# A change to a kernel

A Trainium2 kernel in raw Bass. Each change is traced through the code before it is run; then its result is given, and at the end why.

## The inputs

The reference program's inputs, by name, type and shape:

~~~text
x: float32 [1250, 768]
src: int32 [41250]
dst: int32 [41250]
L0_gnn_W: float32 [768, 768]
L0_gnn_b: float32 [768]
L1_gnn_W1: float32 [768, 1024]
L1_gnn_a_src1: float32 [4, 256]
L1_gnn_a_dst1: float32 [4, 256]
L1_gnn_b1: float32 [1024]
L1_gnn_g1: float32 [1024]
L1_gnn_be1: float32 [1024]
L1_gnn_Wr1: float32 [768, 1024]
L1_gnn_br1: float32 [1024]
L1_gnn_W2: float32 [1024, 768]
L1_gnn_a_src2: float32 [1, 768]
L1_gnn_a_dst2: float32 [1, 768]
L1_gnn_b2: float32 [768]
L1_gnn_g2: float32 [768]
L1_gnn_be2: float32 [768]
L1_gnn_Wr2: float32 [1024, 768]
L1_gnn_br2: float32 [768]
~~~

## The kernel

This version passes the check below. Parts that the changes do not touch are left out, as marked.

~~~python
from contextlib import ExitStack
import concourse.bass as bass
from concourse import mybir
P = 128
N = 1250
T = -(-N // P)
NP = T * P
LAST = N - (T - 1) * P
E = 41250
ET = -(-E // P)
D = 768
KD = D // P
H, HID = 4, 256
HC = H * HID
KH = HC // P
HS = HID + 2
XS = D + 2
WSCALE = 64.0
LN_EPS = 1e-5
SOFTMAX_EPS = 1e-16
SLOPE = 0.2
NEG_BIG = -3e38
WD = 32
NB = NP // WD
SUBS = P // WD
G = 10
GP = G // 2
ETP = -(-ET // G) * G
IOTAS = 8
TAIL = 3
G_SHIFT = 18
G_INVERSE = -(-2 ** G_SHIFT // G)
EG = -(-ET // P)
KS = 2 * NP
PAD_DST = 2000
RANGE_BIG = 1024.0
# ... lines 37 to 39 left out
PSLOTS = 5
ESLOTS = 3
E_BACK = [ESLOTS if k >= ESLOTS else T - max(j for j in range(T) if j % ESLOTS == k) + k for k in range(T)]
E_CREDIT = max(E_BACK)
EVICT_AT = 3
LN_AT, LN_STEP = 5, 7
TR_AFTER, LOW_AFTER = 3, 10
W2_AT = (17, 18, 19, 27, 28, 29, 30, 38)
WR1_AT = {5: (0,), 6: (1, 2), 7: (3,), 8: (4, 5)}
SHIFT_AT = 4
# ... lines 50 to 52 left out
KB = 1024
def gnn_program(nc, x, src, dst, W0, b0, W1, a_src1, a_dst1, b1, g1, be1, Wr1, br1,
# ... lines 55 to 57 left out
    ALU, AX, ACT = mybir.AluOpType, mybir.AxisListType, mybir.ActivationFunctionType
    ds = bass.ds
    bytes_of = {f32: 4, i32: 4, f16: 2, bf16: 2, i16: 2, u16: 2}
    with ExitStack() as ctx:
        def sem(name):
            return ctx.enter_context(nc.semaphore(name))
        ARENA = 207 * KB
        arena = ctx.enter_context(nc.sbuf_tensor("arena", [P, ARENA // 4], f32))
        psum = ctx.enter_context(nc.psum_tensor("psum", [P, 8 * 512], f32))
# ... lines 67 to 82 left out
        def small(shape, dtype, parts=P):
            nonlocal pos
            v = at(pos, shape, dtype, parts)
            n = 1
            for s in shape:
                n *= s
            pos += -(-n * bytes_of[dtype] // 4) * 4
            return v
# ... lines 91 to 94 left out
        half = small([T], f32)
        flag_i = small([1], i32)
        over = small([1], f32)
        ones_f = small([1], f32)
        deg = small([T], f32)
        deg_hi = small([T], f32)
        dinv = small([T], f32)
# ... lines 102 to 128 left out
        CT = at(20 * KB, [T, NP], u16)
        assert T * NP * 2 == 25 * KB
        assert 4 * ETP <= 16 * 10 * T and pos >= late_pos + 16 * 10 * T
        zero_h = at(125 * KB, [T * WD], f16)
# ... lines 133 to 138 left out
        xt_hi = at(95 * KB, [KD, NP], f16)
        xt_lo = at(110 * KB, [KD, NP], f16)
        w0_hi = at(186 * KB, [KD, D], f16)
        w0_lo = at(195 * KB, [KD, D], f16)
# ... lines 143 to 160 left out
        c_hi = at(45 * KB, [T, NP], f16)
        c_lo = at(70 * KB, [T, NP], f16).rearrange("p t (k n) -> p t k n", k=T)
        hs_hi = at(95 * KB, [T, D], f16)
        hs_lo = at(110 * KB, [T, D], f16)
        x_sb = at(126 * KB, [T, D], f32)
        h_sb = at(156 * KB, [T, D], f32)
# ... lines 167 to 218 left out
        def bank(i, n=512, parts=P):
            return psum[0:parts, 512 * i:512 * i + n]
        p_key, p_lo3, p_min, p_max, p_rng = bank(4, EG * P), bank(5, EG * P), bank(6, EG * P, NB), bank(7, EG * P, NB), bank(4, 2 * NB, 1)
        p_c = [bank(5, T * WD), bank(6, T * WD)]
        p_deg, p_flag = bank(7, 2 * T), psum[0:1, 512 * 7 + 32:512 * 7 + 33]
        p_neg = [psum[:, 512 * i:512 * i + NP // 2].bitcast(f16) for i in (4, 2)]
        p_out = [psum[:, 1024 * i:1024 * i + D] for i in range(2)]
# ... lines 226 to 231 left out
        x1_d = nc.dram_tensor("x1_scratch", [T, P, D], f32).ap()
        r1_d = nc.dram_tensor("r1_scratch", [T, P, HC], f32).ap()
        r2_d = nc.dram_tensor("r2_scratch", [T, P, D], f32).ap()
        neg_d = nc.dram_tensor("neg_scratch", [P, T * NP], bf16).ap()
        as_d = nc.dram_tensor("as_scratch", [8 * NP], f32).ap()
        uv_d = nc.dram_tensor("uv_scratch", [8 * NP], f32).ap()
        as2_d = nc.dram_tensor("as2_scratch", [2 * NP], f32).ap()
        uv2_d = nc.dram_tensor("uv2_scratch", [2 * NP], f32).ap()
        def everywhere(row):
            return row.rearrange("(a n) -> a n", a=1).to_broadcast([P, row.shape[0]])
        S = {n: sem(n) for n in """
            pads edges iotas ident_ok keys_prep keys_tr tile_rows ranges_f ranges_t ranges_i key_shift
            keys_ready0 keys_ready1 keys_free0 keys_free1 blk_done ct_ok blk_free
            x_in0 x_in1 x_in2 x_in3 x_in4 x_in5 x_in6 x_in7 x_in8 x_in9 x_tr xt_hi_ok xt_lo_ok h_done h_read hs_hi_ok hs_lo_ok
            w_in0 w_in1 w_in2 w_in3 w_in4 w_in5 w_hi w_lo clo_ok deg_done dinv_ok over_ok flag_done flag_ok
            neg_tr neg_ok gcn_done gcn_read gcn_var gcn_rstd x1_ok x1_out
            x1_tr x1t_hi_ok x1t_lo_ok as_ok as_tr as_rows as_dram asr0 asr1 max_ok
            xl_done xl_read xl_ones r1_done r1_read r1_sb r1_out0 r1_out1 neg_out
            uv_free uv_ok uv_tr uv_rows uv_dram uvr0 uvr1 ex_ok g_ok pf_ok p_free rsum_ok att_read
# ... lines 251 to 261 left out
            def steps_done(new=0):
                nonlocal here
                here += new
                return here + before
            def enter_loop(i, steps):
                nonlocal before
                outside = (here, before)
                before = before + i * steps
                return outside
            def leave_loop(outside, rounds, steps):
                nonlocal here, before
                assert here - outside[0] == steps, (here - outside[0], steps)
                here, before = outside[0] + rounds * steps, outside[1]
            return steps_done, enter_loop, leave_loop
        X1_ORDER = [s for i in range(T) for s in [("tr", t) for t in (2 * i, 2 * i + 1) if t < T] + [("xl", i)]]
        W_ROWS = [(W0, KD), (W1, KD), (Wr1, KD), (W2, KH), (Wr2, KH)]
        W_FIRST = [sum(k for _, k in W_ROWS[:i]) for i in range(5)]
        W_STAGE = [wst0, wst1, wstr1, wst2, wstr2]
        W_PARTS = [[[hi[:, k, :] for k in range(kn)], [lo[:, k, :] for k in range(kn)]]
                   for hi, lo, kn in ((w0_hi, w0_lo, KD), (w1_hi, w1_lo, KD), (wr1_hi, wr1_lo, KD))] + [
                       [[w2[k][:, m, :] for k in range(KH)] for m in range(2)], [wr2_hi, wr2_lo]]
        @block.sync
        def _(sp):
            full = ET - 1
            sp.wait_ge(S["pads"], 2)
            for a, b in ((src, src_i), (dst, dst_i)):
                sp.dma_start(b[:, 0:2, :], a[0:2 * P * P].rearrange("(g p e) -> p g e", g=2, p=P)).then_inc(S["edges"], 16)
                sp.dma_start(b[0:full - 2 * P, 2, :], a[2 * P * P:full * P].rearrange("(p e) -> p e", e=P)).then_inc(S["edges"], 16)
                sp.dma_start(b[full - 2 * P:full - 2 * P + 1, 2, 0:E - full * P],
                             a[full * P:E].rearrange("(p e) -> p e", p=1)).then_inc(S["edges"], 16)
            def weights(i, ks=None):
                for k in ks if ks is not None else range(W_ROWS[i][1]):
                    q = W_FIRST[i] + k
                    slots = len(W_STAGE[i])
                    before = q - (slots if k >= slots else 6)
                    if before >= 0:
                        sp.wait_ge(S["w_hi"], before + 1)
                        sp.wait_ge(S["w_lo"], before + 1)
                    sp.dma_start(W_STAGE[i][k % slots], W_ROWS[i][0][k * P:(k + 1) * P, :]).then_inc(S[f"w_in{q % 6}"], 16)
            for t in range(T):
# ... lines 302 to 318 left out
            def rows(c, h):
                sp.wait_ge(S["uv_free"], c * H + h + 1)
                for part in range(2):
                    sp.dma_start(uv_row[h % 2][part],
                                 everywhere(uv_d[(part * H + h) * NP + c * W1C:(part * H + h) * NP + (c + 1) * W1C])).then_inc(S[f"uvr{h % 2}"], 16)
# ... lines 324 to 335 left out
            def residual(t):
                if t >= 2:
                    sp.wait_ge(S["h1_ok"], t - 1)
                sp.dma_start(r_ld[t % 2], r1_d[t]).then_inc(S[f"r_in{t % 2}"], 16)
# ... lines 340 to 389 left out
        def _(pool):
# ... lines 391 to 393 left out
            pool.iota(key_io[:, 0].rearrange("p (k w) c -> p k w c", k=T), [[KS, T], [1, WD], [0, 2]], base=0,
                      channel_multiplier=0).then_inc(S["iotas"], 1)
            pool.iota(lo_io, [[1, P], [0, 2]], base=0, channel_multiplier=0).then_inc(S["iotas"], 1)
            for c in range(2):
                pool.iota(thr[:, c:c + 1], [[0, 1]], base=c * WD, channel_multiplier=WD,
                          allow_small_or_imprecise_dtypes=True).then_inc(S["iotas"], 1)
            pool.iota(t_io, [[1, EG * P]], base=0, **loose).then_inc(S["iotas"], 1)
            pool.memset(ident, 0.0).then_inc(S["ident_ok"], 1)
            pool.memset(ident_w, 0.0).then_inc(S["ident_ok"], 1)
# ... lines 403 to 406 left out
            pool.memset(x_sb[:, T - 1, :], 0.0).then_inc(S["pads"], 1)
            pool.memset(zero_h, 0.0).then_inc(S["iotas"], 1)
            pool.memset(ones_h, 1.0).then_inc(S["iotas"], 1)
            pool.memset(ones_f, 1.0).then_inc(S["iotas"], 1)
            pool.memset(half, -0.5).then_inc(S["half_ok"], 1)
            def param(name, row, slot, n=HC):
                pool.dma_start(par_rows[:, slot, 0:n], everywhere(row)).then_inc(S[name], 16)
            flat = "h c -> (h c)"
            pool.wait_ge(S["blk_done"], NB)
            param("par_b0", b0, 2, D)
            param("par_br1", br1, 3)
            param("par_a1s", a_src1.rearrange(flat), 0)
            param("par_a1d", a_dst1.rearrange(flat), 1)
            pool.wait_ge(S["half_ok"], 1)
            pool.wait_ge(S["dinv_ok"], 1)
            pool.tensor_tensor(dinv, deg, half, ALU.pow).then_inc(S["dinv_ok"], 1)
            pool.sem_inc(S["gcn_rstd"], 1)
            with pool.Fori(0, T) as t:
                pool.wait_ge(S["gcn_var"], t + 1)
                pool.wait_ge(S["gcn_rstd"], t + 1)
                pool.tensor_tensor(rstd, veps, half[:, 0:1], ALU.pow).then_inc(S["gcn_rstd"], 1)
            pool.wait_ge(S["x1_ok"], T)
            param("par_b1", b1, 2)
            pool.wait_ge(S["neg_tr"], T)
            pool.wait_ge(S["w_lo"], W_FIRST[2])
            for pair in xl_pairs:
                pool.memset(pair[:, :, :, HID:HID + 2], 1.0).then_inc(S["xl_ones"], 1)
# ... lines 434 to 439 left out
            for t in range(T):
                pool.wait_ge(S["r1_read"], t + 3)
                pool.tensor_tensor(r_st[t % 2], r_st[t % 2], par_rows[:, 3, :], ALU.add).then_inc(S["r1_sb"], 1)
                if t == 3:
                    for h in (2, 3):
# ... lines 445 to 476 left out
            def root(n, js):
                pool.wait_ge(S["ln2_var"], n + 1)
                pool.wait_ge(S["ln2_rstd"], n + 1)
                pool.tensor_tensor(rstd2[:, js], veps2[:, js], half[:, js], ALU.pow).then_inc(S["ln2_rstd"], 1)
# ... lines 481 to 487 left out
        def _(pe):
# ... lines 489 to 494 left out
            for g in range(EG):
                for m, o in enumerate((p_min, p_max)):
                    last = pe.matmul(o[:, g * P:(g + 1) * P], tmm[:, m, g:g + 1].to_broadcast([P, NB]), ident,
                                     start=True, stop=True)
            last.then_inc(S["tile_rows"], 1)
            def transposes(t):
                pe.wait_ge(S[f"x_in{t}"], 16)
                if t >= 2:
                    pe.wait_ge(S["h_read"], t - 1)
                else:
                    pe.wait_ge(S["ident_ok"], 4)
                for k in range(KD):
                    last = pe.transpose(p_out[t % 2][:, k * P:(k + 1) * P], x_sb[:, t, k * P:(k + 1) * P], ident)
                last.then_inc(S["x_tr"], 1)
            transposes(0)
            transposes(1)
            pe.wait_ge(S["ranges_f"], 1)
            for c in range(2):
                last = pe.matmul(p_rng[:, c * NB:(c + 1) * NB], span[:, c:c + 1], ident[0:NB, 0:NB], start=True, stop=True)
            last.then_inc(S["ranges_t"], 1)
            def product(o, lhs, rhs, t, kn, width, ks=None):
                for k in ks or range(kn):
                    for n, part in enumerate(lhs):
                        for m, w in enumerate(rhs[:2 - n]):
                            for a in range(0, width, 512):
                                b = min(a + 512, width)
                                ins = pe.matmul(o[:, a:b], part[:, k, ds(t * P, P)], w[:, k, a:b],
                                                start=(k == 0 and n == 0 and m == 0), stop=(k == kn - 1 and n == 1))
                return ins
            def project_nodes(t, ks):
                if 0 in ks:
                    pe.wait_ge(S["w_lo"], KD)
                    pe.wait_ge(S["xt_lo_ok"], t + 1)
                last = product(p_out[t % 2], (xt_hi, xt_lo), (w0_hi, w0_lo), t, KD, D, ks)
                if KD - 1 in ks:
                    last.then_inc(S["h_done"], 1)
            rounds = pe.alloc_register("pe_rounds")
            counts = [pe.alloc_register(f"pe_groups{i}") for i in range(2)]
            def count_block(b):
                slot = b % 2
                pe.reg_load(rounds, n_groups[0:1, b:b + 1])
                end = pe.snap(rounds, min_val=1, max_val=ETP // G)
                if b >= 2:
                    pe.wait_ge(S["blk_free"], b - 1)
                pe.matmul(p_c[slot], zero_h[:, 0:P], zero_h, start=True, stop=False)
                with pe.Fori(0, end):
                    pe.wait_ge(S[f"keys_ready{slot}"], counts[slot])
                    for i in range(G):
                        last = pe.matmul(p_c[slot], ring_lo[slot][:, i // 2, :, i % 2], ring_key[slot][:, i // 2, :, i % 2],
                                         start=False, stop=False)
                    last.then_inc(S[f"keys_free{slot}"], 1)
                    pe.reg_add(counts[slot], counts[slot], 1)
                t, row = b // SUBS, b % SUBS * WD
                pe.matmul(p_c[slot][:, t * WD:(t + 1) * WD], ident_w[0:WD, P - WD - row:2 * P - WD - row], ident_h[0:WD, 0:WD],
                          start=False, stop=True).then_inc(S["blk_done"], 1)
            def degrees(t):
                for n, made in ((0, "blk_free"), (1, "clo_ok")):
                    pe.wait_ge(S[made], t + 1 if n else (t + 1) * SUBS)
                    for k in range(T):
                        c = c_lo[:, t, k, :] if n else c_hi[:, k, t * P:(t + 1) * P]
                        last = pe.matmul(p_deg[:, n * T + t:n * T + t + 1], c, ones_h[:, 0:1], start=(k == 0), stop=(k == T - 1))
                last.then_inc(S["deg_done"], 1)
            project_nodes(0, range(KD))
            pe.wait_ge(S["ranges_i"], 1)
            pe.wait_ge(S["iotas"], IOTAS)
            for i in range(2):
                pe.sem_inc(S[f"keys_free{i}"], 1)
                pe.reg_mov(counts[i], 2)
            for t in range(T):
                for j in range(SUBS):
                    count_block(t * SUBS + j)
                    if j == 0 and t + 2 < T:
                        transposes(t + 2)
                    if t + 1 < T:
                        project_nodes(t + 1, range(j * KD // SUBS, (j + 1) * KD // SUBS))
                    if j == 2 and 1 <= t <= T - TAIL:
                        degrees(t - 1)
            for t in range(T - TAIL, T):
                degrees(t)
            pe.wait_ge(S["over_ok"], 1)
            pe.matmul(p_flag, over, ones_f, start=True, stop=True).then_inc(S["flag_done"], 1)
            pe.wait_ge(S["flag_ok"], 1)
            big = pe.alloc_register("big_counts")
            pe.reg_load(big, flag_i[0:1, 0:1])
            pe.sem_inc(S["gcn_read"], 2)
            with pe.Fori(0, T // 2) as i:
                for par in range(2):
                    t = i * 2 + par
                    pe.wait_ge(S["gcn_read"], t + 1)
                    def aggregate(counts, k, low=False):
                        for n, part in enumerate((hs_hi, hs_lo)):
                            for a, b in ((0, 512), (512, D)):
                                ins = pe.matmul(p_out[par][:, a:b], counts, part[:, k, a:b],
                                                start=(not low and k == 0 and n == 0),
                                                stop=(not low and k == T - 1 and n == 1))
                        return ins
                    for k in range(T - 1):
                        pe.wait_ge(S["hs_lo_ok"], k + 1)
                        aggregate(c_hi[:, k, ds(t * P, P)], k)
                    pe.wait_ge(S["hs_lo_ok"], T)
                    with pe.If_ne(big, 0):
                        for k in range(T):
                            aggregate(c_lo[:, ds(t, 1), k, :].rearrange("p a n -> p (a n)"), k, True)
                    aggregate(c_hi[:, T - 1, ds(t * P, P)], T - 1).then_inc(S["gcn_done"], 1)
            def masks():
                pe.wait_ge(S["gcn_read"], T + 2)
                for t in range(T):
                    if t >= 2:
                        pe.wait_ge(S["neg_ok"], t - 1)
                    for k in range(T):
                        last = pe.transpose(p_neg[t % 2][:, k * P:(k + 1) * P], c_hi[:, k, t * P:(t + 1) * P], ident_h)
                    last.then_inc(S["neg_tr"], 1)
                pe.wait_ge(S["neg_ok"], T)
            pe.wait_ge(S["gcn_read"], T + 1)
            pe.sem_inc(S["x1t_lo_ok"], 2)
            pe.sem_inc(S["xl_read"], 2)
            for what, t in X1_ORDER:
                if what == "tr":
                    pe.wait_ge(S["x1_ok"], t + 1)
                    pe.wait_ge(S["x1t_lo_ok"], t + 1)
                    for k in range(KD):
                        last = pe.transpose(p_tr[t % 2][:, k * P:(k + 1) * P], x1_sb[:, t, k * P:(k + 1) * P], ident)
                    last.then_inc(S["x1_tr"], 1)
                    if t == 1:
                        masks()
                else:
                    pe.wait_ge(S["w_lo"], W_FIRST[2])
                    pe.wait_ge(S["x1t_lo_ok"], t + 3)
                    pe.wait_ge(S["xl_read"], t + 1)
# ... lines 624 to 629 left out
            def r1_tile(t, par):
                pe.wait_ge(S["r1_read"], t + 1)
                product(p_x[par], (x1t_hi, x1t_lo), (wr1_hi, wr1_lo), t, KD, HC).then_inc(S["r1_done"], 1)
# ... lines 633 to 642 left out
            def product2(o, t, rhs):
                for k in range(KH):
                    for n, part in enumerate((h1t_hi[t], h1t_lo[t])):
                        for m, w in enumerate(rhs[:2 - n]):
                            for a, b in ((0, 512), (512, D)):
                                ins = pe.matmul(o[:, a:b], part[:, k, :], w[k][:, a:b],
                                                start=(k == 0 and n == 0 and m == 0), stop=(k == KH - 1 and n == 1))
                return ins
            def xl2_tile(t):
                pe.wait_ge(S["h1t_lo_ok"], t + 1)
                if t >= 2:
                    pe.wait_ge(S["xl2_lo_ok"], t - 1)
                product2(p_x[t % 2], t, W_PARTS[3]).then_inc(S["xl2_done"], 1)
            def h1_transposes(t):
                pe.wait_ge(S["h1_ok"], t + 1)
                if t:
                    pe.wait_ge(S["h1t_lo_ok"], t)
                for k in range(KH):
                    last = pe.transpose(p_h[:, k * P:(k + 1) * P], att[t][:, k * P:(k + 1) * P], ident)
                last.then_inc(S["h1_tr"], 1)
            def attend1(n):
                ch, k = n // T, n % T
                pe.wait_ge(S["pf_ok"], n + 1)
                for j in range(C1):
                    if k == 0 and ch:
                        pe.wait_ge(S["att_read"], (ch - 1) * C1 + j + 1)
                    last = pe.matmul(p_att[:, j, 0:HID + 1], pf[n % PSLOTS][:, j * P:(j + 1) * P],
                                     xl[ch % H][:, k, 0:HID + 1], start=(k == 0), stop=(k == T - 1))
                last.then_inc(S["p_free"], 1)
# ... lines 672 to 699 left out
            def attend(c, k, j):
                for m, (p, xl2, w) in enumerate(((pp_hi, xl2_hi, D + 1), (pp_hi, xl2_lo, D), (pp_lo, xl2_hi, D + 1))):
                    for a, b in ((0, 512), (512, w)):
                        ins = pe.matmul(psum[:, ds((c % 2) * 2048 + j * 1024 + a, b - a)],
                                        p[k % P2SLOTS][:, j * P:(j + 1) * P], xl2[:, k, a:b],
                                        start=(k == 0 and m == 0), stop=(k == T - 1 and m == 2))
                return ins
            with pe.Fori(0, T // C2 - 1) as c:
                pe.wait_ge(S["att2_read"], c + 1)
                for k in range(T):
                    pe.wait_ge(S["pl2_ok"], c * T + k + 1)
                    for j in range(C2):
                        last = attend(c, k, j)
                    last.then_inc(S["p2_free"], 1)
            c = T // C2 - 1
            pe.wait_ge(S["att2_read"], c + 1)
            for j in range(C2):
                for k in range(T):
                    pe.wait_ge(S["pl2_ok"], c * T + k + 1)
                    last = attend(c, k, j)
                last.then_inc(S["last_done"], 1)
        @block.scalar
        def _(act):
            awaited = act.alloc_register("awaited")
            def cast(out_, in_, signal, scale=1.0):
                act.activation(out_, in_, ACT.Copy, scale=scale).then_inc(signal, 1)
            def weights(i, ks=None):
                for k in ks if ks is not None else range(W_ROWS[i][1]):
                    q = W_FIRST[i] + k
                    act.wait_ge(S[f"w_in{q % 6}"], 16 * (q // 6 + 1))
                    cast(W_PARTS[i][0][k], W_STAGE[i][k % len(W_STAGE[i])], S["w_hi"], WSCALE)
            def xt_high(t):
                act.wait_ge(S["x_tr"], t + 1)
                cast(xt_hi[:, :, t * P:(t + 1) * P], p_out[t % 2].rearrange("p (k n) -> p k n", k=KD), S["xt_hi_ok"])
            xt_high(0)
            xt_high(1)
            weights(0)
            for t in range(T):
                act.wait_ge(S["h_done"], t + 1)
                cast(h_sb[:, t, :], p_out[t % 2], S["h_read"], 1 / WSCALE)
                for j in range(SUBS):
                    b = t * SUBS + j
                    act.wait_ge(S["blk_done"], b + 1)
                    for m, signal in ((CT, "ct_ok"), (c_hi, "blk_free")):
                        cast(m[:, :, b * WD:(b + 1) * WD], p_c[b % 2].rearrange("p (k j) -> p k j", k=T), S[signal])
                    if j == 0 and t + 2 < T:
                        xt_high(t + 2)
            act.wait_ge(S["h_read"], T)
            act.wait_ge(S["dinv_ok"], 2)
            for t in range(T):
                act.activation(hs_hi[:, t, :], h_sb[:, t, :], ACT.Copy, scale=dinv[:, t:t + 1]).then_inc(S["hs_hi_ok"], 1)
            act.wait_ge(S["hs_lo_ok"], T)
            weights(1)
            for what, t in X1_ORDER:
                if what == "tr":
                    act.wait_ge(S["x1_tr"], t + 1)
                    cast(x1t_hi[:, :, t * P:(t + 1) * P], p_tr[t % 2].rearrange("p (k n) -> p k n", k=KD), S["x1t_hi_ok"])
# ... lines 757 to 768 left out
            def xl2_high(t):
                act.wait_ge(S["xl2_done"], t + 1)
                cast(xl2_hi[:, t, 0:D], p_x[t % 2][:, 0:D], S["xl2_hi_ok"], 1 / WSCALE)
            def h1_high(t):
                act.wait_ge(S["h1_tr"], t + 1)
                cast(h1t_hi[t], p_h.rearrange("p (k n) -> p k n", k=KH), S["h1t_hi_ok"])
            def evict(ch):
                act.wait_ge(S["rsum_ok"], ch + 1)
                for j in range(C1):
                    act.activation(att[ch // H * C1 + j][:, ch % H * HID:(ch % H + 1) * HID], p_att[:, j, 0:HID], ACT.Copy,
                                   scale=rsum[:, j:j + 1]).then_inc(S["att_read"], 1)
            def exps(n):
                ch, k, s = n // T, n % T, n % ESLOTS
                if k == EVICT_AT and ch:
                    evict(ch - 1)
                if k == 0:
                    act.wait_ge(S[f"uvr{ch % 2}"], (ch // 2 + 1) * 32)
                if n >= ESLOTS:
                    act.wait_ge(S["pf_ok"], n - ESLOTS + 1)
                for e, row, a in ((e1, uv_row[ch % 2][0], asd), (e2, uv_row[ch % 2][1], as_s)):
                    act.activation(e[s], row, ACT.Exp, bias=a[:, ch % H, k:k + 1]).then_inc(S["ex_ok"], 1)
# ... lines 790 to 813 left out
                def high2(k):
                    act.reg_mov(awaited, c * T + k + 1 + E_CREDIT)
                    act.wait_ge(S["iotas"], IOTAS)
                    act.wait_ge(S["pf2_ok"], awaited)
                    act.reg_mov(awaited, c * T + k + 1)
                    act.wait_ge(S["iotas"], IOTAS)
                    act.wait_ge(S["p2_free"], awaited)
                    cast(pp_hi[k % P2SLOTS], ppf[k % ESLOTS], S["ph2_ok"])
# ... lines 822 to 831 left out
        def _(dve):
            steps_done, enter_loop, leave_loop = step_count()
            awaited = dve.alloc_register("awaited")
            def weights(i, ks=None):
                for k in ks if ks is not None else range(W_ROWS[i][1]):
                    q = W_FIRST[i] + k
                    dve.wait_ge(S[f"w_in{q % 6}"], 16 * (q // 6 + 1))
                    dve.wait_ge(S["w_hi"], q + 1)
                    dve.scalar_tensor_tensor(W_PARTS[i][1][k], W_STAGE[i][k % len(W_STAGE[i])], WSCALE, W_PARTS[i][0][k],
                                             ALU.mult, ALU.subtract).then_inc(S["w_lo"], 1)
# ... lines 842 to 903 left out
            def xt_low(t):
                dve.wait_ge(S["xt_hi_ok"], t + 1)
                cols = slice(t * P, (t + 1) * P)
                dve.tensor_tensor(xt_lo[:, :, cols], p_out[t % 2].rearrange("p (k n) -> p k n", k=KD), xt_hi[:, :, cols],
                                  ALU.subtract).then_inc(S["xt_lo_ok"], 1)
# ... lines 909 to 917 left out
            r0, r1 = dve.alloc_register("dve_first"), dve.alloc_register("dve_end")
            def one_hots(b):
                slot = b % 2
                dve.reg_load(r0, range_i[0:1, b:b + 1])
                dve.reg_load(r1, range_i[0:1, b + NB:b + NB + 1])
                first, end = dve.snap(r0, min_val=0, max_val=2 * ETP - G), dve.snap(r1, min_val=G, max_val=2 * ETP)
                with dve.Fori(first, end, G) as tile:
                    g = nc.s_assert_within(tile, 0, 2 * ETP - G, skip_runtime_bounds_check_because="the loop ends at 2 ETP at most, in steps of G from its start")
                    def pairs(v, width):
                        return v[:, ds(g, G)].rearrange("p (a c) -> p a c", c=2).unsqueeze(2).to_broadcast([P, GP, width, 2])
                    dve.wait_ge(S[f"keys_free{slot}"], counts[slot])
                    dve.tensor_tensor(ring_lo[slot], lo_io.unsqueeze(1).to_broadcast([P, GP, P, 2]), pairs(lo_s, P), ALU.is_equal)
                    dve.tensor_tensor(ring_key[slot], key_io[:, b % SUBS].unsqueeze(1).to_broadcast([P, GP, T * WD, 2]),
                                      pairs(key_s, T * WD), ALU.is_equal).then_inc(S[f"keys_ready{slot}"], 1)
                    dve.reg_add(counts[slot], counts[slot], 1)
            def low_counts(t):
                dve.wait_ge(S["blk_free"], (t + 1) * SUBS)
                cols = slice(t * P, (t + 1) * P)
                dve.tensor_tensor(c_lo[:, t], CT[:, :, cols], c_hi[:, :, cols], ALU.subtract).then_inc(S["clo_ok"], 1)
            for t in range(T):
                if t:
                    for i in range(2):
                        dve.wait_ge(S[f"keys_ready{i}"], counts[i])
                    dve.tensor_scalar(key_s, key_s, float(-P), None, ALU.add).then_inc(S["key_shift"], 1)
                    dve.wait_ge(S["key_shift"], t)
                for j in range(SUBS):
                    one_hots(t * SUBS + j)
                    if j == 1 and t + 2 < T:
                        xt_low(t + 2)
                    if j == 2 and 1 <= t <= T - TAIL:
                        low_counts(t - 1)
            for i in range(2):
                dve.wait_ge(S[f"keys_ready{i}"], counts[i])
            for t in range(T - TAIL, T):
                low_counts(t)
            dve.wait_ge(S["deg_done"], T)
            dve.tensor_copy(deg_hi, p_deg[:, 0:T]).then_inc(S["dve"], 1)
            dve.wait_ge(S["dve"], steps_done(1))
            dve.tensor_tensor(deg, p_deg[:, T:2 * T], deg_hi, ALU.add).then_inc(S["dinv_ok"], 1)
            dve.wait_ge(S["dinv_ok"], 1)
            dve.tensor_scalar(zz[:, 0, :], deg, float(F16_EXACT), None, ALU.is_gt).then_inc(S["dve"], 1)
            dve.wait_ge(S["dve"], steps_done(1))
            dve.tensor_reduce(over, zz[:, 0, :], axis=AX.X, op=ALU.max).then_inc(S["over_ok"], 1)
            dve.wait_ge(S["flag_done"], 1)
            dve.tensor_copy(flag_i[0:1], p_flag).then_inc(S["flag_ok"], 1)
            dve.wait_ge(S["dinv_ok"], 2)
            for t in range(T):
                dve.wait_ge(S["hs_hi_ok"], t + 1)
                dve.scalar_tensor_tensor(hs_lo[:, t, :], h_sb[:, t, :], dinv[:, t:t + 1], hs_hi[:, t, :],
                                         ALU.mult, ALU.subtract).then_inc(S["hs_lo_ok"], 1)
            def moments(y, width, signal):
                for m in range(2):
                    ins = dve.bn_stats(stats[:, m, :], y[:, m * width // 2:(m + 1) * width // 2])
                ins.then_inc(S["dve"], 1)
                dve.wait_ge(S["dve"], steps_done(1))
                dve.bn_aggr(mv, stats.rearrange("p a b -> p (a b)")).then_inc(S["dve"], 1)
                dve.wait_ge(S["dve"], steps_done(1))
                dve.tensor_scalar(veps, mv[:, 1:2], LN_EPS, None, ALU.add).then_inc(signal, 1)
            dve.wait_ge(S["par_b0"], 16)
            for t in range(T):
                xt, y = x_sb[:, t, :], y0[:, t % 2, :]
                dve.wait_ge(S["gcn_done"], t + 1)
                dve.scalar_tensor_tensor(y, p_out[t % 2], dinv[:, t:t + 1], xt, ALU.mult, ALU.add).then_inc(S["gcn_read"], 1)
                dve.wait_ge(S["gcn_read"], t + 3)
                dve.tensor_tensor(y, y, par_rows[:, 2, 0:D], ALU.add).then_inc(S["dve"], 1)
                dve.wait_ge(S["dve"], steps_done(1))
                moments(y, D, S["gcn_var"])
                dve.wait_ge(S["gcn_rstd"], t + 2)
                dve.tensor_scalar(xt, y, mv[:, 0:1], rstd, ALU.subtract, ALU.mult).then_inc(S["x1_ok"], 1)
                dve.wait_ge(S["x1_ok"], t + 1)
                if 2 <= t < 2 + KD:
                    weights(1, [t - 2])
            def masks():
                for t in range(T):
                    dve.wait_ge(S["neg_tr"], t + 1)
                    dve.tensor_scalar(neg[:, t, :], p_neg[t % 2], 0.0, NEG_BIG, ALU.is_equal, ALU.mult).then_inc(S["neg_ok"], 1)
            def max_as(row, col, t, out_, mask):
                dve.wait_ge(S["dve"], steps_done() - 1)
                dve.tensor_tensor_reduce(out=out_, in0=mask, in1=row, scale=1.0, scalar=NEG_BIG,
                                         op0=ALU.add, op1=ALU.max, accum_out=mx[:, col, t:t + 1]).then_inc(S["dve"], 1)
                steps_done(1)
            def project(t, heads, width, psum_, junk_, rows=(0, 1)):
                if t:
                    dve.wait_ge(S["dve"], steps_done())
                for j in range(2 * heads):
                    a = slice(j % heads * width, (j % heads + 1) * width)
                    ins = dve.tensor_tensor_reduce(out=junk_[:, j, :], in0=psum_[:, a], in1=par_rows[:, rows[j // heads], a], scale=1.0,
                                                   scalar=0.0, op0=ALU.mult, op1=ALU.add, accum_out=asd_w[:, j, t:t + 1])
                ins.then_inc(S["dve"], 1)
                steps_done(1)
# ... lines 1008 to 1046 left out
            def shifts(heads, signal):
                ad, z, m = asd[:, heads:2 * heads, :], zz[:, 0:heads, :], mm[:, 0:heads, :]
                dve.tensor_tensor(z, mx[:, 0:heads, :], ad, ALU.add).then_inc(S["dve"], 1)
                dve.wait_ge(S["dve"], steps_done(1))
                dve.scalar_tensor_tensor(m, z, SLOPE, z, ALU.mult, ALU.max).then_inc(S["dve"], 1)
                dve.wait_ge(S["dve"], steps_done(1))
                dve.tensor_tensor(uv[:, 0:heads, :], ad, m, ALU.subtract).then_inc(S["dve"], 1)
                dve.wait_ge(S["dve"], steps_done(1))
                dve.scalar_tensor_tensor(uv[:, heads:2 * heads, :], ad, SLOPE, m, ALU.mult, ALU.subtract).then_inc(signal, 1)
# ... lines 1056 to 1059 left out
            def xl2_low(t):
                dve.wait_ge(S["xl2_hi_ok"], t + 1)
                if t == 0:
                    dve.wait_ge(S["par_a2s"], 16)
                    dve.wait_ge(S["par_a2d"], 16)
                project(t, 1, D, p_x[t % 2], a2_junk, rows=(3, 2))
                dve.scalar_tensor_tensor(xl2_lo[:, t, 0:D], p_x[t % 2][:, 0:D], 1 / WSCALE, xl2_hi[:, t, 0:D],
                                         ALU.mult, ALU.subtract).then_inc(S["xl2_lo_ok"], 1)
            def sums(ch):
                dve.wait_ge(S["p_free"], (ch + 1) * T)
                dve.tensor_scalar(ssum, p_att[:, :, HID:HID + 1].rearrange("p j n -> p (j n)"), SOFTMAX_EPS, None, ALU.add).then_inc(S["dve"], 1)
                dve.wait_ge(S["dve"], steps_done(1))
                if ch:
                    dve.wait_ge(S["att_read"], ch * C1)
                dve.reciprocal(rsum, ssum).then_inc(S["rsum_ok"], 1)
# ... lines 1075 to 1088 left out
            def norm_start(t):
                y = att[t]
                dve.wait_ge(S["att_read"], (t // C1 * H + H - 1) * C1 + t % C1 + 1)
                moments(y, HC, S["ln_var"])
                dve.scalar_tensor_tensor(y, y, mv[:, 0:1], par_rows[:, 1, :], ALU.subtract, ALU.mult).then_inc(S["dve"], 1)
                steps_done(1)
            def norm_end(t):
                y = att[t]
                dve.wait_ge(S["ln_rstd"], t + 2)
                dve.wait_ge(S["dve"], steps_done())
                dve.scalar_tensor_tensor(y, y, rstd, par_rows[:, 0, :], ALU.mult, ALU.add).then_inc(S["dve"], 1)
                dve.wait_ge(S["dve"], steps_done(1))
                dve.wait_ge(S[f"r_in{t % 2}"], (t // 2 + 1) * 16)
                dve.scalar_tensor_tensor(y, y, 0.0, r_ld[t % 2], ALU.max, ALU.add).then_inc(S["h1_ok"], 1)
            def h1_low(t):
                dve.wait_ge(S["h1t_hi_ok"], t + 1)
                dve.tensor_tensor(h1t_lo[t], p_h.rearrange("p (k n) -> p k n", k=KH), h1t_hi[t], ALU.subtract).then_inc(S["h1t_lo_ok"], 1)
# ... lines 1106 to 1168 left out
                def low2(k):
                    dve.wait_ge(S["ph2_ok"], c * T + k + 1)
                    dve.tensor_tensor(pp_lo[k % P2SLOTS], ppf[k % ESLOTS], pp_hi[k % P2SLOTS], ALU.subtract).then_inc(S["pl2_ok"], 1)
# ... lines 1172 to 1234 left out
_INS = ["x", "src", "dst", "L0_gnn_W", "L0_gnn_b", "L1_gnn_W1", "L1_gnn_a_src1", "L1_gnn_a_dst1", "L1_gnn_b1",
        "L1_gnn_g1", "L1_gnn_be1", "L1_gnn_Wr1", "L1_gnn_br1", "L1_gnn_W2", "L1_gnn_a_src2", "L1_gnn_a_dst2",
        "L1_gnn_b2", "L1_gnn_g2", "L1_gnn_be2", "L1_gnn_Wr2", "L1_gnn_br2"]
def kernel(**inputs):
# ... lines 1239 to 1244 left out
    for name in _INS:
        a = _np.ascontiguousarray(inputs[name])
        arrays[f"in_{name}_dram"] = a
        args.append(nc.dram_tensor(f"in_{name}_dram", a.shape, _mybir.dt.from_np(a.dtype), kind="ExternalInput").ap())
    out = nc.dram_tensor("out_dram", (N, D), _mybir.dt.float32, kind="ExternalOutput").ap()
# ... lines 1250 to 1253 left out
~~~

## The check

Each version is built for the chip and then run in the instruction-level simulator with its race detector on. The run must end, and the outputs must be finite and agree with the reference within bounds. A version can fail by a data race, a semaphore race, a deadlock, NaN or inf, wrong values, a read of memory that it has not written, or a refusal by the build. The simulator fills memory that was never written with NaN and refuses most reads of bytes that still belong to an earlier tile.

## Change 1, to the kernel above

~~~diff
--- before.py
+++ after.py
@@ -241,7 +241,7 @@
             return row.rearrange("(a n) -> a n", a=1).to_broadcast([P, row.shape[0]])
         S = {n: sem(n) for n in """
             pads edges iotas ident_ok keys_prep keys_tr tile_rows ranges_f ranges_t ranges_i key_shift
-            keys_ready0 keys_ready1 keys_free0 keys_free1 blk_done ct_ok blk_free
+            keys_ready0 keys_ready1 keys_free0 keys_free1 blk_done ct_ok blk_free blk_clear
             x_in0 x_in1 x_in2 x_in3 x_in4 x_in5 x_in6 x_in7 x_in8 x_in9 x_tr xt_hi_ok xt_lo_ok h_done h_read hs_hi_ok hs_lo_ok
             w_in0 w_in1 w_in2 w_in3 w_in4 w_in5 w_hi w_lo clo_ok deg_done dinv_ok over_ok flag_done flag_ok
             neg_tr neg_ok gcn_done gcn_read gcn_var gcn_rstd x1_ok x1_out
@@ -274,6 +274,12 @@
                 here, before = outside[0] + rounds * steps, outside[1]
             return steps_done, enter_loop, leave_loop
         X1_ORDER = [s for i in range(T) for s in [("tr", t) for t in (2 * i, 2 * i + 1) if t < T] + [("xl", i)]]
+        PIECES = [(u, k) for u in range(1, T) for k in range(KD)]
+        WORK = [[p for i, p in enumerate(PIECES) if i * NB // len(PIECES) == b] for b in range(NB)]
+        H_END = {b: u for b in range(NB) for u, k in WORK[b] if k == KD - 1}
+        TR_IN = {0: 2, **{b + 1: u + 2 for b, u in H_END.items() if u + 2 < T}}
+        LOW_IN = {b + 2: u for b, u in TR_IN.items()}
+        EARLY = T - TAIL
         W_ROWS = [(W0, KD), (W1, KD), (Wr1, KD), (W2, KH), (Wr2, KH)]
         W_FIRST = [sum(k for _, k in W_ROWS[:i]) for i in range(5)]
         W_STAGE = [wst0, wst1, wstr1, wst2, wstr2]
@@ -412,14 +418,16 @@
             def param(name, row, slot, n=HC):
                 pool.dma_start(par_rows[:, slot, 0:n], everywhere(row)).then_inc(S[name], 16)
             flat = "h c -> (h c)"
+            pool.wait_ge(S["dinv_ok"], 1)
+            pool.wait_ge(S["half_ok"], 1)
+            pool.tensor_tensor(dinv[:, 0:EARLY], deg[:, 0:EARLY], half[:, 0:EARLY], ALU.pow).then_inc(S["dinv_ok"], 1)
             pool.wait_ge(S["blk_done"], NB)
             param("par_b0", b0, 2, D)
             param("par_br1", br1, 3)
             param("par_a1s", a_src1.rearrange(flat), 0)
             param("par_a1d", a_dst1.rearrange(flat), 1)
-            pool.wait_ge(S["half_ok"], 1)
-            pool.wait_ge(S["dinv_ok"], 1)
-            pool.tensor_tensor(dinv, deg, half, ALU.pow).then_inc(S["dinv_ok"], 1)
+            pool.wait_ge(S["dinv_ok"], 3)
+            pool.tensor_tensor(dinv[:, EARLY:T], deg[:, EARLY:T], half[:, EARLY:T], ALU.pow).then_inc(S["dinv_ok"], 1)
             pool.sem_inc(S["gcn_rstd"], 1)
             with pool.Fori(0, T) as t:
                 pool.wait_ge(S["gcn_var"], t + 1)
@@ -521,12 +529,13 @@
                                 ins = pe.matmul(o[:, a:b], part[:, k, ds(t * P, P)], w[:, k, a:b],
                                                 start=(k == 0 and n == 0 and m == 0), stop=(k == kn - 1 and n == 1))
                 return ins
-            def project_nodes(t, ks):
-                if 0 in ks:
-                    pe.wait_ge(S["w_lo"], KD)
+            def project_nodes(t, k):
+                if k == 0:
                     pe.wait_ge(S["xt_lo_ok"], t + 1)
-                last = product(p_out[t % 2], (xt_hi, xt_lo), (w0_hi, w0_lo), t, KD, D, ks)
-                if KD - 1 in ks:
+                if t == 0:
+                    pe.wait_ge(S["w_lo"], k + 1)
+                last = product(p_out[t % 2], (xt_hi, xt_lo), (w0_hi, w0_lo), t, KD, D, [k])
+                if k == KD - 1:
                     last.then_inc(S["h_done"], 1)
             rounds = pe.alloc_register("pe_rounds")
             counts = [pe.alloc_register(f"pe_groups{i}") for i in range(2)]
@@ -534,9 +543,7 @@
                 slot = b % 2
                 pe.reg_load(rounds, n_groups[0:1, b:b + 1])
                 end = pe.snap(rounds, min_val=1, max_val=ETP // G)
-                if b >= 2:
-                    pe.wait_ge(S["blk_free"], b - 1)
-                pe.matmul(p_c[slot], zero_h[:, 0:P], zero_h, start=True, stop=False)
+                pe.wait_ge(S["blk_clear"], b + 1)
                 with pe.Fori(0, end):
                     pe.wait_ge(S[f"keys_ready{slot}"], counts[slot])
                     for i in range(G):
@@ -554,48 +561,60 @@
                         c = c_lo[:, t, k, :] if n else c_hi[:, k, t * P:(t + 1) * P]
                         last = pe.matmul(p_deg[:, n * T + t:n * T + t + 1], c, ones_h[:, 0:1], start=(k == 0), stop=(k == T - 1))
                 last.then_inc(S["deg_done"], 1)
-            project_nodes(0, range(KD))
-            pe.wait_ge(S["ranges_i"], 1)
-            pe.wait_ge(S["iotas"], IOTAS)
             for i in range(2):
                 pe.sem_inc(S[f"keys_free{i}"], 1)
                 pe.reg_mov(counts[i], 2)
-            for t in range(T):
-                for j in range(SUBS):
-                    count_block(t * SUBS + j)
-                    if j == 0 and t + 2 < T:
-                        transposes(t + 2)
-                    if t + 1 < T:
-                        project_nodes(t + 1, range(j * KD // SUBS, (j + 1) * KD // SUBS))
-                    if j == 2 and 1 <= t <= T - TAIL:
-                        degrees(t - 1)
-            for t in range(T - TAIL, T):
+            for k in range(KD):
+                project_nodes(0, k)
+            pe.wait_ge(S["ranges_i"], 1)
+            pe.wait_ge(S["iotas"], IOTAS)
+            for b in range(NB):
+                count_block(b)
+                if b in TR_IN:
+                    transposes(TR_IN[b])
+                for t, k in WORK[b]:
+                    project_nodes(t, k)
+                if b % SUBS == 2 and 1 <= b // SUBS <= EARLY:
+                    degrees(b // SUBS - 1)
+            for t in range(EARLY, T):
                 degrees(t)
-            pe.wait_ge(S["over_ok"], 1)
-            pe.matmul(p_flag, over, ones_f, start=True, stop=True).then_inc(S["flag_done"], 1)
+            def aggregate(par, counts, k, low=False):
+                for n, part in enumerate((hs_hi, hs_lo)):
+                    for a, b in ((0, 512), (512, D)):
+                        ins = pe.matmul(p_out[par][:, a:b], counts, part[:, k, a:b],
+                                        start=(not low and k == 0 and n == 0),
+                                        stop=(not low and k == T - 1 and n == 1))
+                return ins
+            def low_counts(par, t):
+                for k in range(T):
+                    aggregate(par, c_lo[:, ds(t, 1), k, :].rearrange("p a n -> p (a n)"), k, True)
+            pe.wait_ge(S["h_read"], T)
+            for k in range(T - 1):
+                pe.wait_ge(S["hs_lo_ok"], k + 1)
+                for par in range(2):
+                    aggregate(par, c_hi[:, k, par * P:(par + 1) * P], k)
+                if k == EARLY - 1:
+                    pe.wait_ge(S["over_ok"], 1)
+                    pe.matmul(p_flag, over, ones_f, start=True, stop=True).then_inc(S["flag_done"], 1)
             pe.wait_ge(S["flag_ok"], 1)
             big = pe.alloc_register("big_counts")
             pe.reg_load(big, flag_i[0:1, 0:1])
+            pe.wait_ge(S["hs_lo_ok"], T)
+            with pe.If_ne(big, 0):
+                for par in range(2):
+                    low_counts(par, par)
+            for par in range(2):
+                aggregate(par, c_hi[:, T - 1, par * P:(par + 1) * P], T - 1).then_inc(S["gcn_done"], 1)
             pe.sem_inc(S["gcn_read"], 2)
-            with pe.Fori(0, T // 2) as i:
+            with pe.Fori(1, T // 2) as i:
                 for par in range(2):
                     t = i * 2 + par
                     pe.wait_ge(S["gcn_read"], t + 1)
-                    def aggregate(counts, k, low=False):
-                        for n, part in enumerate((hs_hi, hs_lo)):
-                            for a, b in ((0, 512), (512, D)):
-                                ins = pe.matmul(p_out[par][:, a:b], counts, part[:, k, a:b],
-                                                start=(not low and k == 0 and n == 0),
-                                                stop=(not low and k == T - 1 and n == 1))
-                        return ins
                     for k in range(T - 1):
-                        pe.wait_ge(S["hs_lo_ok"], k + 1)
-                        aggregate(c_hi[:, k, ds(t * P, P)], k)
-                    pe.wait_ge(S["hs_lo_ok"], T)
+                        aggregate(par, c_hi[:, k, ds(t * P, P)], k)
                     with pe.If_ne(big, 0):
-                        for k in range(T):
-                            aggregate(c_lo[:, ds(t, 1), k, :].rearrange("p a n -> p (a n)"), k, True)
-                    aggregate(c_hi[:, T - 1, ds(t * P, P)], T - 1).then_inc(S["gcn_done"], 1)
+                        low_counts(par, t)
+                    aggregate(par, c_hi[:, T - 1, ds(t * P, P)], T - 1).then_inc(S["gcn_done"], 1)
             def masks():
                 pe.wait_ge(S["gcn_read"], T + 2)
                 for t in range(T):
@@ -734,19 +753,31 @@
             xt_high(0)
             xt_high(1)
             weights(0)
-            for t in range(T):
+            act.wait_ge(S["iotas"], IOTAS)
+            def clear(b):
+                if b < NB:
+                    cast(p_c[b % 2], zero_h, S["blk_clear"])
+            def h_evict(t):
                 act.wait_ge(S["h_done"], t + 1)
                 cast(h_sb[:, t, :], p_out[t % 2], S["h_read"], 1 / WSCALE)
-                for j in range(SUBS):
-                    b = t * SUBS + j
-                    act.wait_ge(S["blk_done"], b + 1)
-                    for m, signal in ((CT, "ct_ok"), (c_hi, "blk_free")):
-                        cast(m[:, :, b * WD:(b + 1) * WD], p_c[b % 2].rearrange("p (k j) -> p k j", k=T), S[signal])
-                    if j == 0 and t + 2 < T:
-                        xt_high(t + 2)
+            clear(0)
+            clear(1)
+            h_evict(0)
+            for b in range(NB):
+                act.wait_ge(S["blk_done"], b + 1)
+                for m, signal in ((CT, "ct_ok"), (c_hi, "blk_free")):
+                    cast(m[:, :, b * WD:(b + 1) * WD], p_c[b % 2].rearrange("p (k j) -> p k j", k=T), S[signal])
+                act.wait_ge(S["blk_free"], b + 1)
+                act.wait_ge(S["ct_ok"], b + 1)
+                clear(b + 2)
+                if b in TR_IN:
+                    xt_high(TR_IN[b])
+                if b in H_END:
+                    h_evict(H_END[b])
             act.wait_ge(S["h_read"], T)
-            act.wait_ge(S["dinv_ok"], 2)
             for t in range(T):
+                if t in (0, EARLY):
+                    act.wait_ge(S["dinv_ok"], 2 if t == 0 else 4)
                 act.activation(hs_hi[:, t, :], h_sb[:, t, :], ACT.Copy, scale=dinv[:, t:t + 1]).then_inc(S["hs_hi_ok"], 1)
             act.wait_ge(S["hs_lo_ok"], T)
             weights(1)
@@ -934,37 +965,45 @@
                 dve.wait_ge(S["blk_free"], (t + 1) * SUBS)
                 cols = slice(t * P, (t + 1) * P)
                 dve.tensor_tensor(c_lo[:, t], CT[:, :, cols], c_hi[:, :, cols], ALU.subtract).then_inc(S["clo_ok"], 1)
-            for t in range(T):
-                if t:
+            def degree_sums(first, end):
+                dve.wait_ge(S["deg_done"], end)
+                dve.tensor_copy(deg_hi[:, first:end], p_deg[:, first:end]).then_inc(S["dve"], 1)
+                dve.wait_ge(S["dve"], steps_done(1))
+                dve.tensor_tensor(deg[:, first:end], p_deg[:, T + first:T + end], deg_hi[:, first:end], ALU.add).then_inc(S["dinv_ok"], 1)
+            def hs_low(t):
+                dve.wait_ge(S["hs_hi_ok"], t + 1)
+                dve.scalar_tensor_tensor(hs_lo[:, t, :], h_sb[:, t, :], dinv[:, t:t + 1], hs_hi[:, t, :],
+                                         ALU.mult, ALU.subtract).then_inc(S["hs_lo_ok"], 1)
+            for b in range(NB):
+                t, j = b // SUBS, b % SUBS
+                if t and j == 0:
                     for i in range(2):
                         dve.wait_ge(S[f"keys_ready{i}"], counts[i])
                     dve.tensor_scalar(key_s, key_s, float(-P), None, ALU.add).then_inc(S["key_shift"], 1)
                     dve.wait_ge(S["key_shift"], t)
-                for j in range(SUBS):
-                    one_hots(t * SUBS + j)
-                    if j == 1 and t + 2 < T:
-                        xt_low(t + 2)
-                    if j == 2 and 1 <= t <= T - TAIL:
-                        low_counts(t - 1)
+                one_hots(b)
+                if b in LOW_IN:
+                    xt_low(LOW_IN[b])
+                if j == 2 and 1 <= t <= EARLY:
+                    low_counts(t - 1)
+                if b == NB - 3:
+                    degree_sums(0, EARLY)
             for i in range(2):
                 dve.wait_ge(S[f"keys_ready{i}"], counts[i])
-            for t in range(T - TAIL, T):
+            for t in range(EARLY, T):
                 low_counts(t)
-            dve.wait_ge(S["deg_done"], T)
-            dve.tensor_copy(deg_hi, p_deg[:, 0:T]).then_inc(S["dve"], 1)
-            dve.wait_ge(S["dve"], steps_done(1))
-            dve.tensor_tensor(deg, p_deg[:, T:2 * T], deg_hi, ALU.add).then_inc(S["dinv_ok"], 1)
-            dve.wait_ge(S["dinv_ok"], 1)
+            for t in range(2):
+                hs_low(t)
+            degree_sums(EARLY, T)
+            dve.wait_ge(S["dinv_ok"], 3)
             dve.tensor_scalar(zz[:, 0, :], deg, float(F16_EXACT), None, ALU.is_gt).then_inc(S["dve"], 1)
             dve.wait_ge(S["dve"], steps_done(1))
             dve.tensor_reduce(over, zz[:, 0, :], axis=AX.X, op=ALU.max).then_inc(S["over_ok"], 1)
             dve.wait_ge(S["flag_done"], 1)
             dve.tensor_copy(flag_i[0:1], p_flag).then_inc(S["flag_ok"], 1)
-            dve.wait_ge(S["dinv_ok"], 2)
-            for t in range(T):
-                dve.wait_ge(S["hs_hi_ok"], t + 1)
-                dve.scalar_tensor_tensor(hs_lo[:, t, :], h_sb[:, t, :], dinv[:, t:t + 1], hs_hi[:, t, :],
-                                         ALU.mult, ALU.subtract).then_inc(S["hs_lo_ok"], 1)
+            dve.wait_ge(S["dinv_ok"], 4)
+            for t in range(2, T):
+                hs_low(t)
             def moments(y, width, signal):
                 for m in range(2):
                     ins = dve.bn_stats(stats[:, m, :], y[:, m * width // 2:(m + 1) * width // 2])
~~~

### Trace

1. Hunks in order.
 - Semaphore list: adds `blk_clear`.
 - Tables: `PIECES`, `WORK`, `H_END`, `TR_IN`, `LOW_IN`, and `EARLY = T - TAIL`.
 - Pool: `dinv` is computed as columns 0:EARLY and EARLY:T, and `dinv_ok` now counts to 4.
 - PE `project_nodes`: takes one k; `w_lo` is awaited per chunk, at t = 0 only.
 - PE `count_block`: the zero matmul with `start=True` and its `blk_free` wait go; a `blk_clear` wait replaces them (banks 5 and 6).
 - PE main loop: runs over b; tiles 0 and 1 of the aggregation leave the Fori, and the flag matmul moves into their loop over k.
 - ACT: `clear(b)` writes zeros to `p_c`; evictions and transposes follow the tables; `dinv_ok` is awaited at 2 and 4.
 - DVE: split `degree_sums`, two early `hs_low`, the flag sequence, then the other `hs_low`.

2. Constants: N = 1250, P = 128 give T = 10; SUBS = 4, NB = 40, KD = 6, TAIL = 3, EARLY = 7. `PIECES` has 9*6 = 54 items, so piece i lands in block floor(i*40/54). Node tile u ends at piece 6u-1: u=1 has i=5, block 3; u=2 has i=11, block 8; u=3 has i=17, block 12; u=4 has i=23, block 17; u=9 has i=53, block 39. `TR_IN` is then {0: 2, 4: 3, 9: 4, 13: 5, ...}, and `LOW_IN` is {2: 2, 6: 3, 11: 4, ...}.
 Does a tile arrive before its product? Tile 2 starts at i = 6, block 4; its transpose is in block 0, and its low part follows DVE block 2. Tile 3 starts at i = 12, block 8; its transpose is in 4 and its low part follows 6. The last tile, 9, starts at i = 48, block 35; u = 7 ends at i = 41, block 30, so the transpose is in 31 and the low part follows 33. The order holds.
 `transposes(3)` overwrites `p_out[1]` and waits `h_read` >= 2; ACT does `h_evict(1)` at b = 3, after `blk_done` 4, which PE gives before its block 4 work. No cycle arises there.

3. Can zeros from ACT replace the opening `start=True` matmul? The Trainium skill's PSUM page says ScalarE writes leave the written bits alone, and that a zero seed with no first flag gives the same sum whether a bit is set or clear. `zero_h` is [T*WD] f16, 320 columns, matching `p_c`; the output is f32, a legal 4-byte PSUM write. For reuse, ACT waits `blk_free` and `ct_ok` at b+1 before `clear(b + 2)` on the same slot. PE waits `blk_clear` at b+1. The values hold.

4. Do the first clears collide with key preparation? `p_lo3` is bank 5 and `p_min` bank 6. ACT reaches `clear(0)` and `clear(1)` after `x_tr` 2, the `w_in` waits and `iotas`; none names `ranges_f`. The removed zero matmul came after PE's `ranges_i` wait. An indirect order could come through SP's `w_lo` wait if `wst0` has under six slots and the DVE makes the ranges before its weights. The slot count and the DVE reads are in left-out lines. This stays a possible bank race, not an established one.

5. Is `dinv_ok` met by mixed increments? The DVE's `degree_sums(0, EARLY)` gives 1. Pool waits 1 and gives 2. ACT waits 2, writes `hs_hi`, and the DVE waits `hs_hi_ok` in `hs_low(0)` before the second `degree_sums` gives 3. Pool waits 3 and gives 4. Each count is ordered after the previous one. Pool's wait for `blk_done` between them needs no DVE step beyond the one-hots, so it ends.

6. Does the first `degree_sums` hang at b = 37? It waits `deg_done` 7. PE runs `degrees(6)` at b = 30 (30 % 4 = 2, 30 // 4 = 7), needing `blk_free` 28 and `clo_ok` 7. `low_counts(6)` is at DVE b = 30. Seven is reached. PE's next bank 7 write, `degrees(7)`, follows `count_block(39)`, whose keys the DVE makes after both its bank 7 reads; VectorE is strict FIFO. No overlap.

7. Overlays: `hs_hi` lies on `xt_hi` at 95 KB and `hs_lo` on `xt_lo` at 110 KB. ACT waits `h_read` T first, so all ten products are over; `hs_lo` follows `hs_hi_ok`. The reads of the old bytes are finished. PE also waits `h_read` T before `p_out` is restarted.

8. Now the aggregation of tiles 0 and 1 against the DVE's flag sequence. On PE: `for k in range(T - 1): pe.wait_ge(S["hs_lo_ok"], k + 1)`, with the flag matmul at `if k == EARLY - 1`, that is k = 6. On the DVE: `for t in range(2): hs_low(t)`, then `degree_sums(EARLY, T)`, the comparison, the reduce giving `over_ok`, then `dve.wait_ge(S["flag_done"], 1)`. Only afterwards comes `for t in range(2, T): hs_low(t)`.
 Trip k = 0 waits `hs_lo_ok` 1, given by `hs_low(0)`. Trip k = 1 waits 2, given by `hs_low(1)`. Trip k = 2 waits 3. Who gives the third? Only `hs_low(2)`, which the DVE places after its `flag_done` wait.
 Who gives `flag_done`? The one increment is on PE's `pe.matmul(p_flag, over, ones_f, ...)`, inside trip k = 6, after waits for `hs_lo_ok` 3, 4, 5, 6 and 7. PE waits for 3 while the DVE waits for a matmul four trips later.

9. Can anything else break this cycle? ACT runs ahead with `hs_hi` up to T once `dinv_ok` is 4, then stops at `hs_lo_ok` T; it raises neither semaphore. Pool gives `dinv_ok` 4 and goes on to `gcn_var`, which the DVE has not reached. In the old code the flag matmul stood before any `hs_lo_ok` wait, so the DVE could pass. With two early `hs_low` calls the flag matmul could be reached only at k <= 1; it is at 6. Both waits are in straight code, independent of edge data.

10. Other places: `If_ne(big, 0)` now sits between k = 8 and k = 9 with the flag loaded beforehand, as needed. `pe.sem_inc(S["gcn_read"], 2)` and the Fori from 1 let t = 2 wait 3, met by the DVE's first read. These lines lie beyond the stall.

11. Weighing: the bank 5 and 6 clear is possible but hangs on unseen lines, and would be met earlier if real. The cycle between `flag_done` and `hs_lo_ok` is certain on every schedule: PE stands at k = 2 and the DVE at `flag_done`. The forecast is a hang, the simulator stopping with engines waiting on each other.

Verdict before the run: it deadlocks (chance of passing: 3 in 100).

### Result

The version failed with a data race.

~~~text
PsumBankConflict: PSUM bank conflict (core 0): Activation WRITE(psum) and the earlier DVE READ(psum) both use PSUM bank 5, partitions 0-31, and nothing orders them: the earlier instruction is DVE instruction #14 and engine Activation is only synchronized with DVE instructions through #7.
Prior Instruction I-6590 : DVE TensorCopy out=[dt.int16@arena_set+994:[[105984, 128], [1, 330]]] in=[dt.float32@psum_set+2561:[[4096, 128], [1, 330]]]  update:S[dve]++1
Current Instruction I-5646 : ACT Activation wait:S[iotas]>=8 out=[dt.float32@psum_set+2560:[[4096, 128], [1, 320]]] in=[dt.float16@arena_set+64000:[[105984, 128], [1, 320]], 0, 1, 0] func=ActivationFunctionType.Copy  update:S[blk_clear]++1
~~~

## Trying a fix

Step 4 found this: ACT's `clear(0)` writes bank 5 beside DVE's earlier read #14, ACT being ordered only through #7. The first clears need `h_done` and `ranges_i`, as the removed matmul had. Step 8's cycle also needs mending: seven `hs_low` calls must precede the flag wait.

~~~diff
--- before.py
+++ after.py
@@ -761,7 +761,8 @@
                 act.wait_ge(S["h_done"], t + 1)
                 cast(h_sb[:, t, :], p_out[t % 2], S["h_read"], 1 / WSCALE)
+            h_evict(0)
+            act.wait_ge(S["ranges_i"], 1)
             clear(0)
             clear(1)
-            h_evict(0)
             for b in range(NB):
                 act.wait_ge(S["blk_done"], b + 1)
@@ -993,5 +994,5 @@
             for t in range(EARLY, T):
                 low_counts(t)
-            for t in range(2):
+            for t in range(EARLY):
                 hs_low(t)
             degree_sums(EARLY, T)
@@ -1003,5 +1004,5 @@
             dve.tensor_copy(flag_i[0:1], p_flag).then_inc(S["flag_ok"], 1)
             dve.wait_ge(S["dinv_ok"], 4)
-            for t in range(2, T):
+            for t in range(EARLY, T):
                 hs_low(t)
             def moments(y, width, signal):
~~~

After `h_done` 1 and `ranges_i` 1, ACT inherits the ordering PE had before its zero matmul, so banks 5 and 6 should be free. Neither wait needs a clear. `hs_low(0)` to `hs_low(6)` need only `dinv_ok` 2 and supply PE through k = 6, where the flag matmul stands. The remaining risk is the earlier `keys_free` increment, which no longer follows PE's `iotas` wait; DVE's own waits lie in left-out lines. Chance of passing: 68 in 100.

The patched version stopped with an error in the simulator.

~~~text
RuntimeError: I-603: start=False matmul into psum outside an open accumulation group in that PSUM bank (none started, already stopped, or the data belongs to another group): missing start=True?
~~~

### A second try, on top of the first

The bank 5 conflict no longer stops the run; a fault it hid now shows, and step 8's part remains untested. The message refuses I-603, a `start=False` matmul in a bank with no open accumulation group; it names neither bank nor line. In `count_block`, change 1 removed the only `start=True` matmul into `p_c`, while the G matmuls of each round and the closing identity matmul all have `start=False`. ACT's zeros give the right sum, but an ACT write opens no group, so step 3 settled the values only. This repair opens each block's group on PE. The first matmul of a round cannot do so, since later rounds would restart the sum. The removed zero matmul is restored behind the `blk_clear` wait, covering all 320 columns; ACT's clear remains as hand-over.

~~~diff
--- before.py
+++ after.py
@@ -545,4 +545,5 @@
                 end = pe.snap(rounds, min_val=1, max_val=ETP // G)
                 pe.wait_ge(S["blk_clear"], b + 1)
+                pe.matmul(p_c[slot], zero_h[:, 0:P], zero_h, start=True, stop=False)
                 with pe.Fori(0, end):
                     pe.wait_ge(S[f"keys_ready{slot}"], counts[slot])
~~~

Every block again opens its group over the columns that the rounds and the closing matmul write. The opener follows `blk_clear` b + 1, so ACT's evictions and clear of that bank are finished, and PE has already waited for `iotas`, which covers `zero_h`. No new wait is added. What remains is untested code beyond I-603: the split `dinv` and the mended flag order. A second hidden fault there weighs most. Chance of passing: 69 in 100.

The patched version passed the check.

The pass bears out both causes together; no run tested step 8's hunk alone, and the version was not run on a chip. The patch orders the first clears behind the reads and gives back PE's opening matmul. That matmul only answers a rule of the simulator (a chip's sum would not need it), and it leaves ACT's clears redundant and `blk_clear` more order than `blk_free` alone. The removed matmul had no `h_done` wait: PE raises it. No run shows that the first clears need `h_done` beside `ranges_i`. The line that raises `ranges_i` is left out, so that it comes after read #14 rests on the runs and not on printed code. Seven early calls are not a must: the flag matmul at k = 1 would also do. Beside `dinv_ok` 2, `hs_low` needs `h_read` T.

## Why change 1 failed

The deciding rule is on the Trainium skill's PSUM page: two engines on one bank and quadrant need an order, whichever columns they touch. Before the change PE's `ranges_i` wait and the product before it stood ahead of the first write. The page measures a ScalarE write against a VectorE read as `PSUM_COLLISION` with wrong data, so a chip would be harmed whenever they overlap (not run); a clear that came before the read would also replace values that it reads by zeros.

The second fault has its own rule: the simulator accepts a `start=False` matmul such as those of `count_block` only inside a group that a `start=True` matmul opened in that bank. A chip keeps only the written bits, and by the same page a zero seed gives the same sum with the bit set or clear, so that sum would come out right there (not run).

The trace in hindsight. Step 4 had the place and both banks, and step 11 then set it aside: "possible but hangs on unseen lines, and would be met earlier if real". It let an unproven order through SP's `w_lo` wait weigh against the printed waits. The printed code leaned the other way: ACT's `weights` waits only for `w_in`; `iotas` is raised by Pool in every printed increment; and both printed `transposes` that ACT awaits there precede PE's waits for `ranges_f` and `ranges_i`. Step 4 listed these waits but did not conclude that none of them replaced `ranges_i`.

Step 3's "The values hold" covered the sum and the reuse. It asked neither what orders the first clear nor whether the simulator accepts a matmul sum that no matmul opened.

Step 5's claim that Pool's `blk_done` wait "needs no DVE step beyond the one-hots" is false: PE's blocks also wait for `xt_lo_ok` and `clo_ok`, and the DVE runs its first `degree_sums` before the last one-hots. The order of the four `dinv_ok` counts is not affected. The cycle of steps 8 and 9 follows from the code, but lies after the race and was never reached unmended. The patched version lacks it: seven `hs_low` calls come before the flag wait.

To carry over. When the first write of a reused PSUM bank moves to another engine, list the waits that stood before the old write and check that the new engine still comes, directly or through another engine, after the bank's earlier readers and writers. Ask also which matmul still opens the accumulation group. Rank a missing order that is met early above a certain cycle that comes later.
